# A change to a kernel

A Trainium2 kernel in raw Bass. Each change is traced through the code before it is run; then its result is given, and at the end why.

## The inputs

From the reference program:

~~~python
kernel_name = 'mk_metaformer_d1_conv_nchw128_r2_7d71d3'
_drawn_inputs = setup_inputs
def setup_inputs(seed: int=0):
    np.random.seed(seed)
    _w = jnp.asarray
    def _rec_inputs():
        import jax
        import jax.numpy as jnp
        _gk = jax.random.key(seed)
        x = 7.22e-05 + 1 * jax.random.normal(jax.random.fold_in(_gk, 1), (16, 64, 32, 32), jnp.float32)
        return x
    x = _rec_inputs()
    def _L0_conv_setup():
        import jax, jax.numpy as jnp
        import numpy as np
        from jax import lax
        def _conv2d_nchw(x, w, pad_h):
            return lax.conv_general_dilated(x, w, window_strides=(1, 1), padding=((pad_h, pad_h), (0, 0)), dimension_numbers=('NCHW', 'OIHW', 'NCHW'))
        key = jax.random.key(seed)
        ks = jax.random.split(key, 7)
        B, C, S, W = (16, 64, 32, 32)
        NH = 64
        return {'image': jax.random.normal(ks[0], (B, C, S, W), dtype=jnp.float32), 'w_itos': jax.random.normal(ks[1], (4 * NH, C, 3, 1), dtype=jnp.float32) * 0.05, 'b_itos': jax.random.normal(ks[2], (4 * NH,), dtype=jnp.float32) * 0.05, 'w_stos': jax.random.normal(ks[3], (4 * NH, NH, 3, 1), dtype=jnp.float32) * 0.05, 'b_stos': jax.random.normal(ks[4], (4 * NH,), dtype=jnp.float32) * 0.05, 'h0': jax.random.normal(ks[5], (NH, W, 1), dtype=jnp.float32), 'c0': jax.random.normal(ks[6], (NH, W, 1), dtype=jnp.float32)}
    _L0_conv_all = _L0_conv_setup()
    _L0_conv_in = {k: v for k, v in _L0_conv_all.items() if k in ('w_itos', 'b_itos', 'w_stos', 'b_stos', 'h0', 'c0')}
    del _L0_conv_all
    def _L0_ffn_setup():
        import jax, jax.numpy as jnp
        import numpy as np
        B, S, D, E, H, O, K = (256, 1024, 64, 32, 256, 64, 8)
        key = jax.random.key(seed)
        k0, k1, k2, k3 = jax.random.split(key, 4)
        x = jax.random.normal(k0, (B, S, D), dtype=jnp.float32)
        gate_w = jax.random.normal(k1, (E, D), dtype=jnp.float32) * (1.0 / np.sqrt(D))
        gate_b = jnp.zeros((E,), dtype=jnp.float32)
        weight1 = jax.random.uniform(k2, (E, D + 1, H), dtype=jnp.float32, minval=-1.0, maxval=1.0) * (1.0 / np.sqrt(D + 1))
        weight2 = jax.random.uniform(k3, (E, H + 1, O), dtype=jnp.float32, minval=-1.0, maxval=1.0) * (1.0 / np.sqrt(H + 1))
        return {'x': x, 'gate_w': gate_w, 'gate_b': gate_b, 'weight1': weight1, 'weight2': weight2}
    _L0_ffn_all = _L0_ffn_setup()
    _L0_ffn_in = {k: v for k, v in _L0_ffn_all.items() if k in ('gate_w', 'gate_b', 'weight1', 'weight2')}
    del _L0_ffn_all
    return {'x': x, 'L0_conv_w_itos': _L0_conv_in['w_itos'], 'L0_conv_b_itos': _L0_conv_in['b_itos'], 'L0_conv_w_stos': _L0_conv_in['w_stos'], 'L0_conv_b_stos': _L0_conv_in['b_stos'], 'L0_conv_h0': _L0_conv_in['h0'], 'L0_conv_c0': _L0_conv_in['c0'], 'L0_ffn_gate_w': _L0_ffn_in['gate_w'], 'L0_ffn_gate_b': _L0_ffn_in['gate_b'], 'L0_ffn_weight1': _L0_ffn_in['weight1'], 'L0_ffn_weight2': _L0_ffn_in['weight2']}
def setup_inputs(seed=0):
    import zlib
    import numpy as np
    out = dict(_drawn_inputs(seed))
    spreads = {'L0_ffn_gate_b': (0.0, 0.1)}
    factors = {'L0_conv_b_stos': 3.137,
     'L0_ffn_gate_w': 8.0,
     'L0_ffn_weight1': 8.0,
     'L0_ffn_weight2': 8.0}
    for name, (base, spread) in spreads.items():
        noise = np.random.default_rng([zlib.crc32(name.encode()), seed]).standard_normal(out[name].shape)
        drawn = base * np.exp(spread * noise) if base else spread * noise
        out[name] = jnp.asarray(drawn.astype(out[name].dtype))
    for name, factor in factors.items():
        out[name] = (out[name] * factor).astype(out[name].dtype)
    return out
~~~

## The kernel

This version passes the check below. Parts that the changes do not touch are left out, as marked.

~~~python
from contextlib import ExitStack
import concourse.bass as bass
from concourse import mybir
F32 = mybir.dt.float32
F16 = mybir.dt.float16
ACT = mybir.ActivationFunctionType
ALU = mybir.AluOpType
AX = mybir.AxisListType
B, C, S, W = 16, 64, 32, 32
E, K, H = 32, 8, 256
NB = B // 2
COLS = NB * W
RT = 4
TOK = RT * W
NT = S // RT
NG = NB // 2
QUAD = 4
# ... lines 18 to 26 stand in the diff
    def shift(self, d):
        p = self.par + d
        return Tile(self.n + d, self.half + p // 2, p % 2)
def known(v):
    return isinstance(v, int)
def wait(eng, sem, value):
    if not known(value) or value > 0:
        eng.wait_ge(sem, value)
def metaformer(nc, x, w_itos, b_itos, w_stos, b_stos, h0, c0, gate_w, gate_b, w1, w2, out, scratch0, scratch1):
    ctx = ExitStack()
    with ctx:
        def sb(name, shape, dt=F32):
            return ctx.enter_context(nc.sbuf_tensor(name, shape, dt))
        def sem(name):
            return ctx.enter_context(nc.semaphore(name))
# ... lines 42 to 50 stand in the diff
        gw_mean = sb("gw_mean", [2 * E, 1])
        gw = sb("gw", [128, 2 * E])
        gbias = sb("gbias", [128, 1])
        pow_exp = sb("pow_exp", [128, B])
        w1s = sb("w1s", [C + 1, E, H])
# ... lines 56 to 74 stand in the diff
        th_g = sb("th_g", [128, COLS])
        h32 = sb("h32", [128, 2, COLS])
        cell = sb("cell", [128, 2, COLS])
# ... lines 78 to 84 stand in the diff
        r1 = sb("r1", [128, B])
        r1t = sb("r1t", [B, TOK])
        rfs = sb("rfs", [128, NT, B])
        rbf = sb("rbf", [128, NG, TOK])
        lgr = sb("lgr", [128, NG, TOK])
# ... lines 90 to 95 left out
        rsum = sb("rsum", [128, NG])
        pooled = sg_o[:, :].rearrange("p (g c) -> p g c", c=C)
# ... lines 98 to 112 stand in the diff
        ps_lg, ps_r = psum[6], psum[7]
        PICK_BANKS = psum[4:6] + psum[0:2]
        HID_BANKS = psum[0:2] + psum[4:6]
        HT_BANKS = psum[2:4] + psum[6:8]
        Y_BANKS = psum[4:8]
        s_const = sem("s_const")
# ... lines 119 to 126 left out
        s_lgr = sem("s_lgr")
        s_rsum = sem("s_rsum")
        s_wstep = sem("s_wstep")
        s_wt = sem("s_wt")
        s_whi = sem("s_whi")
        s_wlo = sem("s_wlo")
# ... lines 133 to 140 stand in the diff
        s_r0 = sem("s_r0")
        s_r0t = sem("s_r0t")
        s_r0c = sem("s_r0c")
        s_scr0 = sem("s_scr0")
        s_rb = sem("s_rb")
        s_xr = sem("s_xr")
        s_xhi = sem("s_xhi")
        s_xlo = sem("s_xlo")
        s_stk = sem("s_stk")
        s_conv = sem("s_conv")
        s_gof = sem("s_gof")
        s_gig = sem("s_gig")
# ... lines 153 to 160 left out
        s_x1 = sem("s_x1")
        s_x1f = sem("s_x1f")
        s_ft = sem("s_ft")
        s_xtok = sem("s_xtok")
        s_bn1 = sem("s_bn1")
        s_fin1 = sem("s_fin1")
        s_r1 = sem("s_r1")
        s_rfs = sem("s_rfs")
        s_r1t = sem("s_r1t")
        s_r1c = sem("s_r1c")
        s_scr1 = sem("s_scr1")
        s_rbf = sem("s_rbf")
        s_lg = sem("s_lg")
        s_lgm = sem("s_lgm")
# ... lines 175 to 194 left out
        s_y = sem("s_y")
        s_ye = sem("s_ye")
# ... lines 197 to 203 stand in the diff
            return slice(C * h, C * h + C)
        def lo_rows(h):
            return slice(C * (1 - h), C * (1 - h) + C)
# ... lines 207 to 271 stand in the diff
                q.dma_start(cell[half(h), 0, :].rearrange("p (b w) -> p b w", w=W),
                            c0.rearrange("c w one -> c one w").to_broadcast([C, NB, W])).then_inc(s_init, DMA)
# ... lines 274 to 293 stand in the diff
                phase(t.shift(1))
            phase(t7, last=True)
            keep_x1(t7)
            spread_r1(t7)
            for b in range(NB):
                q.wait_ge(s_ye, 2 * b + 2)
                for h in range(2):
                    q.dma_start(out_cm[h, :, b, :], y[half(h), b % 2, :]).then_inc(s_out[b % 2], DMA)
            for p in range(2):
                q.wait_ge(s_out[p], DMA * NB)
        @block.gpsimd
        def _(p):
            p.memset(gw_rows[:, :], 0.0).then_inc(s_zero, 1)
            p.memset(ident[:, :], 0.0).then_inc(s_const, 1)
            p.wait_ge(s_const, 1)
            p.affine_select(out=ident[:, :], in_=ident[:, :], compare_op=ALU.not_equal, fill=1.0,
                            base=0, pattern=[[-1, 128]], channel_multiplier=1).then_inc(s_const, 1)
            p.memset(pow_exp[:, :], -0.5).then_inc(s_const, 1)
# ... lines 312 to 362 stand in the diff
                phase(t)
                phase(t.shift(1))
            phase(t7, last=True)
            rsqrt1(t7)
            scale_logits(t7)
        @block.scalar
        def _(a):
            def row_scale_parts(t):
                a.wait_ge(s_xr, t.n + 1)
                wait(a, s_stk, DMA * NSTK * t.n)
                a.activation(x_hi[:, :, :], xr[:, :, :, :].rearrange("p s b w -> p s (b w)"), ACT.Copy) \
                    .then_inc(s_xhi, 1)
# ... lines 375 to 379 left out
            def step(t, i):
                n, par = RT * t.n + i, i % 2
                a.wait_ge(s_gof, n + 1)
                wait(a, s_h32, n)
                a.activation(sg_o[:, :], ps_of[par][:, 0:COLS], ACT.Sigmoid, bias=bias[:, 3:4]).then_inc(s_so, 1)
                wait(a, s_cell, n)
                a.activation(sg_f[:, :], ps_of[par][:, COLS:2 * COLS], ACT.Sigmoid, bias=bias[:, 2:3]) \
                    .then_inc(s_sf, 1)
                a.wait_ge(s_h32, n + 1)
                hi_part(n, par, 1 - par)
                a.wait_ge(s_gig, n + 1)
                a.activation(sg_i[:, :], ps_ig[par][:, 0:COLS], ACT.Sigmoid, bias=bias[:, 0:1]).then_inc(s_ig, 1)
                a.activation(th_g[:, :], ps_ig[par][:, COLS:2 * COLS], ACT.Tanh, bias=bias[:, 1:2]) \
                    .then_inc(s_ig, 1)
            def keep_tokens(t):
                for k in range(2):
                    a.wait_ge(s_ft, 2 * t.n + k + 1)
                    a.activation(xtok[:, bass.ds(t.n, 1), 8 * k:8 * k + 8, :].rearrange("p t b c -> p t (b c)"),
# ... lines 398 to 422 stand in the diff
            a.wait_ge(s_wbias, 1)
            phase(t0, first=True)
            with a.Fori(0, (NT - 2) // 2) as k:
                t = Tile(2 * k + 1, k, 1)
                phase(t)
                phase(t.shift(1))
            phase(t7, last=True)
            keep_tokens(t7)
            keep_logits(t7)
            for g in range(NG):
                a.wait_ge(s_sub, 2 * g + 2)
                tokens = lg[:, g, :, :].rearrange("p t k -> p (t k)")
# ... lines 435 to 439 left out
            a.activation(pool_t[0:C, :, 0:B], psum[3][0:C, :].rearrange("p (i e) -> p e i", e=E), ACT.Copy) \
                .then_inc(s_pot, 1)
            for k in range(4):
                a.wait_ge(s_hid, k + 1)
                a.activation(hid[:, 2 * k:2 * k + 2, :].rearrange("p q h -> p (q h)"), HID_BANKS[k][:, :], ACT.Gelu) \
# ... lines 445 to 453 stand in the diff
                v.scalar_tensor_tensor(var[:, 2, :], var[:, 0, :], 0.25, var[:, 0, :], ALU.mult, ALU.mult) \
                    .then_inc(s_fin, 1)
                v.scalar_tensor_tensor(var[:, 3, :], st[:, :, 5], 1.0 / C, var[:, 1, :], ALU.mult, ALU.add) \
# ... lines 457 to 481 stand in the diff
                v.tensor_tensor(x_lo[:, :, :], xr[:, :, :, :].rearrange("p s b w -> p s (b w)"), x_hi[:, :, :],
                                ALU.subtract).then_inc(s_xlo, 1)
            def lo_part(n, slot, par):
                for h in range(2):
                    v.wait_ge(s_hhi, 2 * (n + 1) + h + 1)
# ... lines 487 to 492 stand in the diff
                wait(v, s_cell, n)
                if not (known(t.n) and n < 2):
                    v.wait_ge(s_x1, n - 1)
                v.tensor_tensor(h32[:, par, :], cell[:, par, :], sg_o[:, :], ALU.mult).then_inc(s_h32, 1)
                lo_part(n, par, 1 - par)
                v.wait_ge(s_sf, n + 1)
                v.tensor_tensor(fc[:, :], sg_f[:, :], cell[:, par, :], ALU.mult).then_inc(s_prod, 1)
                v.wait_ge(s_ig, 2 * n + 2)
                v.tensor_tensor(ig[:, :], sg_i[:, :], th_g[:, :], ALU.mult).then_inc(s_prod, 1)
# ... lines 502 to 540 stand in the diff
                                AX.X, ALU.add).then_inc(s_wstep, 1)
# ... lines 542 to 562 stand in the diff
            v.wait_ge(s_gws, 2)
            v.tensor_scalar(gw_mean[:, :], gw_mean[:, :], 1.0 / C, None, ALU.mult).then_inc(s_gws, 1)
            v.wait_ge(s_gws, 3)
            for h in range(2):
                blk = gw_rows[E * h:E * h + E, C * h:C * h + C]
                v.tensor_scalar(blk, blk, gw_mean[E * h:E * h + E, :], None, ALU.subtract).then_inc(s_gws, 1)
            v.wait_ge(s_gwt, 1)
            v.tensor_copy(bias[:, :], ps_lg[:, 448:452]).then_inc(s_wbias, 1)
            v.tensor_copy(gw[:, :], ps_lg[:, 256:256 + 2 * E]).then_inc(s_gwc, 1)
# ... lines 572 to 579 stand in the diff
                t = Tile(2 * k + 1, k, 1)
                phase(t)
                phase(t.shift(1))
            phase(t7, last=True)
# ... lines 584 to 644 left out
            v.tensor_tensor(o_blk[:, :, :, :],
                            psum[1][:, 0:NG * C].rearrange("p (g c) -> p g c", c=C).unsqueeze(2)
                            .to_broadcast([128, NG, 2, C]),
                            rmask[:, :, :].unsqueeze(3).to_broadcast([128, NG, 2, C]), ALU.mult).then_inc(s_ob, 1)
            for n in range(2 * NB):
                b, k = n // 2, n % 2
                v.wait_ge(s_y, n + 1)
# ... lines 652 to 658 stand in the diff
                return pe.transpose(out_, in_, ident[0:rows, 0:rows])
            def conv_rows(t, i):
                n, par = RT * t.n + i, i % 2
                if i == 0:
                    pe.wait_ge(s_stk, DMA * NSTK * (t.n + 1))
                if not (known(t.n) and n < 2):
                    pe.wait_ge(s_ig, 2 * (n - 1))
# ... lines 666 to 718 stand in the diff
                                        x1t[:, t.par, 2 * g + j, :], start=g == 0, stop=g == NG - 1)
# ... lines 720 to 765 stand in the diff
            with pe.Fori(0, (NT - 2) // 2) as k:
                t = Tile(2 * k + 1, k, 1)
                phase(t)
                phase(t.shift(1))
# ... lines 770 to 773 left out
            def turn_picks(g):
                pe.wait_ge(s_pick, g + 1)
                wait(pe, s_ptm, 2 * (g - 1))
                for k in range(2):
                    for m in range(4):
                        ins = turn(PICK_BANKS[2 * (g % 2) + k][:, 128 * m:128 * m + 128], lg[:, g, 4 * k + m, :], 128)
                    ins.then_inc(s_pt, 1)
            def pool(g):
                pe.wait_ge(s_ptm, 2 * g + 2)
                for m in range(NT):
                    for k in range(QUAD):
                        ins = pe.matmul(psum[2][E * k:E * k + E, C * g:C * g + C], pick_t[:, g % 2, m, E * k:E * k + E],
# ... lines 786 to 821 left out
            for g in range(NG):
                ins = turn(psum[1][:, C * g:C * g + C],
# ... lines 824 to 835 left out
def kernel(**inputs):
# ... lines 837 to 840 left out
    arrays, args = {}, []
    for name in _INS:
        a = np.ascontiguousarray(inputs[name])
# ... lines 844 to 850 stand in the diff
~~~

## The check

Each version is built for the chip and then run in the instruction-level simulator with its race detector on. The run must end, and the outputs must be finite and agree with the reference within bounds. A version can fail by a data race, a semaphore race, a deadlock, NaN or inf, wrong values, a read of memory that it has not written, or a refusal by the build. The simulator fills memory that was never written with NaN and refuses most reads of bytes that still belong to an earlier tile.

## Change 1, to the kernel above

~~~diff
--- before.py
+++ after.py
@@ -18,9 +18,13 @@
 GATES = 4 * C
 GATE_ORDER = (3, 2, 0, 1)
 PAD = W + 2
+W_STACKS = ((0, 0, 0), (0, 1, 1), (1, 0, 0), (1, 1, 1), (1, 2, 2), (0, 0, 1), (1, 0, 1))
+X_PARTS, H_PARTS, X_PAIR, H_PAIR = (0, 1), (2, 3, 4), 5, 6
 EPS_CONV, EPS_FFN = 1e-6, 1e-5
 DMA = 16
 BN = 6
+X_LOADS = ((0, 1), (1, 2), (2, 4), (4, 8))
+AHEAD = 4
 class Tile:
     def __init__(self, n, half, par):
         self.n, self.half, self.par = n, half, par
@@ -42,9 +46,9 @@
         ident = sb("ident", [128, 128])
         w_rows = sb("w_rows", [128, 2, 2, 3 * C])
         w_mean = sb("w_mean", [128, 2, 2])
-        w_stack = sb("w_stack", [128, 2, 5, 128])
-        w_hi = sb("w_hi", [128, 5, GATES], F16)
-        w_lo = sb("w_lo", [128, 5, GATES], F16)
+        w_stack = sb("w_stack", [128, 2, len(W_STACKS), 128])
+        w_hi = sb("w_hi", [128, len(W_STACKS), GATES], F16)
+        w_lo = sb("w_lo", [128, len(W_STACKS), GATES], F16)
         b_rows = sb("b_rows", [4, 2, 2 * C])
         bias = sb("bias", [128, 4])
         gw_rows = sb("gw_rows", [2 * E, 2 * C])
@@ -56,19 +60,21 @@
         w2s = sb("w2s", [128, 2, E, C])
         b2_rows = sb("b2_rows", [E, C])
         b2 = sb("b2", [C, E])
-        xin = sb("xin", [128, 2, NB, TOK])
-        xres = sb("xres", [128, 2, NB, TOK])
+        xc = sb("xc", [128, NB, NT, TOK])
         st0 = sb("st0", [128, B, BN])
         v0 = sb("v0", [128, 4, B])
         r0 = sb("r0", [128, B])
-        r0t = sb("r0t", [B, TOK])
+        r0t = sb("r0t", [B, 2, TOK])
         rb_xr = sb("rb_xr", [128, 2, NB * TOK])
         rb = rb_xr[:, 0, :].rearrange("p (b t) -> p b t", b=NB)
         xr = rb_xr[:, 1, :].rearrange("p (s b w) -> p s b w", s=RT, b=NB)
         x_hi = sb("x_hi", [128, RT, COLS], F16)
         x_lo = sb("x_lo", [128, RT, COLS], F16)
-        x_stk = [[sb(f"x_stk{p}{h}", [128, RT, COLS], F16) for h in range(2)] for p in range(2)]
+        x_stks = sb("x_stks", [128, 2, 2, 2, RT * COLS], F16)
+        x_parts = [[x_stks[:, p, h, 0, :].rearrange("p (s c) -> p s c", s=RT) for h in range(2)] for p in range(2)]
+        x_pair = [[x_stks[:, p, h, 1, :].rearrange("p (s c) -> p s c", s=RT) for h in range(2)] for p in range(2)]
         h_stk = [[sb(f"h_stk{p}{h}", [128, NB, PAD], F16) for h in range(2)] for p in range(2)]
+        h_pair = [[sb(f"h_pair{p}{h}", [128, NB, PAD], F16) for h in range(2)] for p in range(2)]
         sg_o = sb("sg_o", [128, COLS])
         sg_f = sb("sg_f", [128, COLS])
         sg_i = sb("sg_i", [128, COLS])
@@ -78,7 +84,6 @@
         fc = sb("fc", [128, COLS])
         ig = sb("ig", [128, COLS])
         x1t = sb("x1t", [128, 2, NB, TOK])
-        x1f = sb("x1f", [128, NB, NT, TOK])
         xtok = sb("xtok", [128, NT, B, C])
         st1 = sb("st1", [128, B, BN])
         v1 = sb("v1", [128, 4, B])
@@ -98,15 +103,16 @@
         pmean = sb("pmean", [128, NG])
         mask = sb("mask", [128, 2])
         rmask = sb("rmask", [128, NG, 2])
-        unpicked = [xin[:, p, :, :].rearrange("p b t -> p (b t)") for p in range(2)]
-        hid = xres[:, :, :, :].rearrange("p a b t -> p (a b t)").rearrange("p (q h) -> p q h", h=H)
+        tail_room = x_stks[:, :, :, :, :].rearrange("p a b c k -> p (a b c k)").bitcast(F32)
+        unpicked = [tail_room[:, NT * TOK * p:NT * TOK * p + NT * TOK] for p in range(2)]
+        y = tail_room[:, 2 * NT * TOK:].rearrange("p (a k) -> p a k", a=2)
+        hid = xtok[:, 0:2, :, :].rearrange("p a b c -> p (a b c)").rearrange("p (q h) -> p q h", h=H)
         hid_t = rb_xr[:, :, :].rearrange("p a (q k j) -> p (a q) k j", k=2, j=128)
         pool_t = w_stack[0:C + 1, :, :, :].rearrange("p a n k -> p (a n k)")[:, 0:2 * B * E] \
             .rearrange("p (e i) -> p e i", e=E)
         o_t = h32[0:C, :, :].rearrange("p a (i e) -> p (a i) e", e=E)
         o_blk = cell[:, :, :].rearrange("p a (g h c) -> p (a g) h c", h=2, c=C)
         pick_t = x1t[:, :, :, :]
-        y = xin[:, :, :, :].rearrange("p a b t -> p a (b t)")
         psum = [ctx.enter_context(nc.psum_tensor(f"ps{i}", [128, 512], F32)) for i in range(8)]
         ps_of, ps_ig = psum[0:2], psum[2:4]
         ps_t = psum[4:6]
@@ -133,8 +139,8 @@
         s_w12 = sem("s_w12")
         s_zero = sem("s_zero")
         s_init = sem("s_init")
-        s_xin = [sem(f"s_xin{p}") for p in range(2)]
-        s_xres = [sem(f"s_xres{p}") for p in range(2)]
+        s_x = [sem(f"s_xload{n}") for n in range(len(X_LOADS))]
+        s_hpair = sem("s_hpair")
         s_p0t = sem("s_p0t")
         s_bn0 = sem("s_bn0")
         s_fin0 = sem("s_fin0")
@@ -197,7 +203,7 @@
         s_out = [sem(f"s_out{p}") for p in range(2)]
         x_cm = x.rearrange("(a b) c s w -> a c b (s w)", a=2)
         out_cm = out.rearrange("(a b) c s w -> a c b (s w)", a=2)
-        NSTK = 4
+        NSTK = 10
         def half(h):
             return slice(C * h, C * h + C)
         def hi_rows(h):
@@ -207,65 +213,67 @@
         block = ctx.enter_context(nc.Block())
         @block.sync
         def _(q):
-            def load_xin(t):
-                if not (known(t.n) and t.n < 2):
-                    q.wait_ge(s_xr, t.n - 1)
-                for h in range(2):
-                    q.dma_start(xin[half(h), t.par, :, :], x_cm[h, :, :, bass.ds(t.n * TOK, TOK)]) \
-                        .then_inc(s_xin[t.par], DMA)
-            def load_xres(t):
-                if not (known(t.n) and t.n < 2):
-                    q.wait_ge(s_x1, RT * (t.n - 1))
-                for h in range(2):
-                    q.dma_start(xres[half(h), t.par, :, :], x_cm[h, :, :, bass.ds(t.n * TOK, TOK)]) \
-                        .then_inc(s_xres[t.par], DMA)
+            def store_r0(n):
+                q.wait_ge(s_r0c, n + 1)
+                if n:
+                    q.wait_ge(s_scr0, DMA * n)
+                q.dma_start(scratch0[n], r0t[:, n % 2, :]).then_inc(s_scr0, DMA)
             def spread_r0(t):
-                q.wait_ge(s_r0c, t.n + 1)
-                q.dma_start(scratch0[:, :], r0t[:, :]).then_inc(s_scr0, DMA)
-                q.wait_ge(s_scr0, DMA * (t.n + 1))
-                wait(q, s_xr, t.n)
+                if known(t.n):
+                    q.wait_ge(s_scr0, DMA * (t.n + 1))
                 for h in range(2):
                     q.dma_start(rb[half(h), :, :],
-                                scratch0.rearrange("(b h) t -> h b t", h=2)[h].partition_broadcast(C)) \
+                                scratch0[bass.ds(t.n, 1)].rearrange("n (b h) t -> h (n b) t", h=2)[h]
+                                .partition_broadcast(C)) \
                         .then_inc(s_rb, DMA)
             def stack_x(t):
                 q.wait_ge(s_xlo, t.n + 1)
                 if not (known(t.n) and t.n < 1):
                     q.wait_ge(s_conv, RT * t.n - 3)
                 for h in range(2):
-                    stk = x_stk[t.par][h]
-                    q.dma_start(stk[0:C, :, :], x_hi[half(h), :, :]).then_inc(s_stk, DMA)
-                    q.dma_start(stk[C:2 * C, :, :], x_lo[half(h), :, :]).then_inc(s_stk, DMA)
+                    parts, pair, below = x_parts[t.par][h], x_pair[t.par][h], x_pair[1 - t.par][h]
+                    q.dma_start(parts[0:C, :, :], x_hi[half(h), :, :]).then_inc(s_stk, DMA)
+                    q.dma_start(parts[C:2 * C, :, :], x_lo[half(h), :, :]).then_inc(s_stk, DMA)
+                    q.dma_start(pair[0:C, 1:RT, :], x_hi[half(h), 0:RT - 1, :]).then_inc(s_stk, DMA)
+                    q.dma_start(pair[C:2 * C, :, :], x_hi[half(h), :, :]).then_inc(s_stk, DMA)
+                    q.dma_start(below[0:C, 0:1, :], x_hi[half(h), RT - 1:RT, :]).then_inc(s_stk, DMA)
             def spread_r1(t):
                 q.wait_ge(s_r1c, t.n + 1)
                 q.dma_start(scratch1[:, :], r1t[:, :]).then_inc(s_scr1, DMA)
                 q.wait_ge(s_scr1, DMA * (t.n + 1))
-                wait(q, s_lgm, t.n)
                 r_g = scratch1.rearrange("(g q) t -> q g t", q=QUAD)
                 for k in range(QUAD):
                     q.dma_start(rbf[E * k:E * k + E, :, :], r_g[k].partition_broadcast(E)).then_inc(s_rbf, DMA)
             def keep_x1(t):
                 q.wait_ge(s_x1, RT * (t.n + 1))
-                q.dma_start(x1f[:, :, bass.ds(t.n, 1), :], x1t[:, t.par, :, :].unsqueeze(2)).then_inc(s_x1f, DMA)
+                q.dma_start(xc[:, :, bass.ds(t.n, 1), :], x1t[:, t.par, :, :].unsqueeze(2)).then_inc(s_x1f, DMA)
             def phase(t, first=False, last=False):
                 if not last:
-                    if not first:
-                        load_xin(t.shift(1))
-                    load_xres(t.shift(1))
+                    spread_r0(t.shift(1))
+                if first:
+                    for n in range(AHEAD, AHEAD + 2):
+                        store_r0(n)
                 if not first:
                     keep_x1(t.shift(-1))
                 if not last:
-                    spread_r0(t.shift(1))
                     stack_x(t.shift(1))
+                if first:
+                    for n in range(AHEAD + 2, NT):
+                        store_r0(n)
                 if not first:
                     spread_r1(t.shift(-1))
             t0, t7 = Tile(0, 0, 0), Tile(NT - 1, (NT - 1) // 2, 1)
-            load_xin(t0)
+            def load_x(k):
+                a, b = X_LOADS[k]
+                for h in range(2):
+                    q.dma_start(xc[half(h), :, a:b, :], x_cm[h, :, :, a * TOK:b * TOK]
+                                .rearrange("c b (n t) -> c b n t", t=TOK)).then_inc(s_x[k], DMA)
+            load_x(0)
             for a in range(2):
                 for n, w in enumerate((w_itos, w_stos)):
                     q.dma_start(w_rows[:, a, n, :], w[128 * a:128 * a + 128].rearrange("o c k one -> o (c k one)")) \
                         .then_inc(s_wld, DMA)
-            load_xin(t0.shift(1))
+            load_x(1)
             for h in range(2):
                 q.dma_start(h32[half(h), 1, :].rearrange("p (b w) -> p b w", w=W),
                             h0.rearrange("c w one -> c one w").to_broadcast([C, NB, W])).then_inc(s_init, DMA)
@@ -274,20 +282,27 @@
             for h in range(2):
                 for n, b in enumerate((b_itos, b_stos)):
                     q.dma_start(b_rows[:, n, half(h)], b.rearrange("(g c) -> g c", c=C)).then_inc(s_wld2, DMA)
+            load_x(2)
             q.wait_ge(s_zero, 1)
             for h in range(2):
                 q.dma_start(gw_rows[E * h:E * h + E, C * h:C * h + C], gate_w).then_inc(s_wld2, DMA)
             for k in range(QUAD):
                 q.dma_start(gbias[E * k:E * k + E, :], gate_b.unsqueeze(1)).then_inc(s_wld2, DMA)
-            load_xres(t0)
             q.dma_start(b2_rows[:, :], w2[:, H, :]).then_inc(s_wld2, DMA)
+            store_r0(0)
             spread_r0(t0)
+            load_x(3)
+            for n in range(1, AHEAD - 1):
+                store_r0(n)
             stack_x(t0)
+            for n in range(AHEAD - 1, AHEAD):
+                store_r0(n)
             phase(t0, first=True)
             q.dma_start(w1s[:, :, :], w1.rearrange("e k h -> k e h")).then_inc(s_w12, DMA)
             for k in range(2):
                 q.dma_start(w2s[:, k, :, :], w2[:, 128 * k:128 * k + 128, :].rearrange("e k o -> k e o")) \
                     .then_inc(s_w12, DMA)
+            q.wait_ge(s_scr0, DMA * NT)
             with q.Fori(0, (NT - 2) // 2) as k:
                 t = Tile(2 * k + 1, k, 1)
                 phase(t)
@@ -312,51 +327,58 @@
             for par in range(2):
                 for h in range(2):
                     p.memset(h_stk[par][h][:, :, :], 0.0).then_inc(s_const, 1)
+                    p.memset(h_pair[par][h][:, :, :], 0.0).then_inc(s_const, 1)
             for h in range(2):
-                p.memset(x_stk[1][h][:, RT - 1, :], 0.0).then_inc(s_const, 1)
-            def rsqrt0(t):
-                p.wait_ge(s_fin0, 5 * (t.n + 1))
-                wait(p, s_r0t, t.n)
+                p.memset(x_parts[1][h][:, RT - 1, :], 0.0).then_inc(s_const, 1)
+                p.memset(x_pair[0][h][0:C, 0, :], 0.0).then_inc(s_const, 1)
+            p.wait_ge(s_const, 15)
+            def rsqrt0(n):
+                p.wait_ge(s_fin0, 5 * (n + 1))
+                wait(p, s_r0t, n)
                 p.tensor_tensor(r0[:, :], v0[:, 1, :], pow_exp[:, :], ALU.pow).then_inc(s_r0, 1)
             def rsqrt1(t):
                 p.wait_ge(s_fin1, 5 * (t.n + 1))
-                wait(p, s_r1t, t.n)
-                wait(p, s_rfs, t.n)
                 p.tensor_tensor(r1[:, :], v1[:, 1, :], pow_exp[:, :], ALU.pow).then_inc(s_r1, 1)
             def residual(t, i):
                 n = RT * t.n + i
-                if i == 0:
-                    p.wait_ge(s_xres[t.par], 2 * DMA * (t.half + 1))
-                    if not (known(t.n) and t.n < 2):
-                        p.wait_ge(s_x1f, DMA * (t.n - 1))
-                        p.wait_ge(s_lg, t.n - 1)
                 p.wait_ge(s_h32, n + 1)
                 rows = slice(W * i, W * i + W)
-                p.tensor_tensor(x1t[:, t.par, :, rows], xres[:, t.par, :, rows],
-                                h32[:, i % 2, :].rearrange("p (b w) -> p b w", w=W), ALU.add).then_inc(s_x1, 1)
+                p.tensor_tensor(x1t[:, t.par, :, rows].unsqueeze(2), xc[:, :, bass.ds(t.n, 1), rows],
+                                h32[:, i % 2, :].rearrange("p (b w) -> p b w", w=W).unsqueeze(2), ALU.add) \
+                    .then_inc(s_x1, 1)
             def scale_logits(t):
                 p.wait_ge(s_lgr, t.n + 1)
                 p.wait_ge(s_rbf, QUAD * DMA * (t.n + 1))
                 p.tensor_tensor(lg[:, :, bass.ds(t.n, 1), :], lgr[:, :, :].unsqueeze(2), rbf[:, :, :].unsqueeze(2),
                                 ALU.mult).then_inc(s_lgm, 1)
+            def scale_rows(t, before, skip):
+                p.wait_ge(s_rb, 2 * DMA * (t.n + 1))
+                wait(p, s_xlo, t.n)
+                order = "p b n (s w) -> p (n s) b w"
+                p.tensor_tensor(xr[:, :, :, :], xc[:, :, skip:, :][:, :, bass.ds(before, 1), :].rearrange(order, w=W),
+                                rb[:, :, :].rearrange("p b (s w) -> p s b w", w=W), ALU.mult).then_inc(s_xr, 1)
             def phase(t, first=False, last=False):
-                residual(t, 0)
-                if not last:
-                    rsqrt0(t.shift(1))
-                residual(t, 1)
-                residual(t, 2)
+                for i in range(RT):
+                    residual(t, i)
+                    if i == 0 and not last:
+                        scale_rows(t.shift(1), t.n, 1)
+                    if first and AHEAD + i < NT:
+                        rsqrt0(AHEAD + i)
+                    if i == 1 and not first:
+                        rsqrt1(t.shift(-1))
                 if not first:
-                    rsqrt1(t.shift(-1))
-                residual(t, 3)
-                if not first:
+                    p.wait_ge(s_x1f, DMA * t.n)
                     scale_logits(t.shift(-1))
             t0, t7 = Tile(0, 0, 0), Tile(NT - 1, (NT - 1) // 2, 1)
-            rsqrt0(t0)
-            p.wait_ge(s_wt, 5)
+            rsqrt0(0)
+            p.wait_ge(s_wt, len(W_STACKS))
             p.memset(pool_t[:, :, :], 0.0).then_inc(s_const2, 1)
             p.wait_ge(s_const2, 1)
             p.memset(pool_t[C:C + 1, :, :], 1.0).then_inc(s_const2, 1)
             p.wait_ge(s_const2, 2)
+            scale_rows(t0, 0, 0)
+            for n in range(1, AHEAD):
+                rsqrt0(n)
             phase(t0, first=True)
             with p.Fori(0, (NT - 2) // 2) as k:
                 t = Tile(2 * k + 1, k, 1)
@@ -398,25 +420,24 @@
                                  ps_t[k][:, :].unsqueeze(1), ACT.Copy).then_inc(s_xtok, 1)
             def keep_logits(t):
                 a.wait_ge(s_lg, t.n + 1)
-                wait(a, s_lgm, t.n)
                 a.activation(lgr[:, :, :].rearrange("p g t -> p (g t)"), ps_lg[:, :], ACT.Copy).then_inc(s_lgr, 1)
             def phase(t, first=False, last=False):
                 step(t, 0)
-                step(t, 1)
                 if not first:
                     keep_tokens(t.shift(-1))
+                step(t, 1)
+                if not last:
+                    row_scale_parts(t.shift(1))
                 step(t, 2)
                 if not first:
                     keep_logits(t.shift(-1))
-                if not last:
-                    row_scale_parts(t.shift(1))
                 step(t, 3)
-            for n in range(5):
-                a.wait_ge(s_wt, min(n // 2 * 2 + 2, 5))
-                a.activation(w_hi[:, n, :], psum[4 + n // 2][:, GATES * (n % 2):GATES * (n % 2) + GATES], ACT.Copy) \
+            for n in range(len(W_STACKS)):
+                a.wait_ge(s_wt, min(n // 2 * 2 + 2, len(W_STACKS)))
+                a.activation(w_hi[:, n, :], psum[n // 2][:, GATES * (n % 2):GATES * (n % 2) + GATES], ACT.Copy) \
                     .then_inc(s_whi, 1)
             a.wait_ge(s_init, 4 * DMA)
-            a.wait_ge(s_const, 7)
+            a.wait_ge(s_const, 11)
             hi_part(-1, 1, 0)
             t0, t7 = Tile(0, 0, 0), Tile(NT - 1, (NT - 1) // 2, 1)
             row_scale_parts(t0)
@@ -445,9 +466,8 @@
                     .then_inc(s_gelu, 1)
         @block.vector
         def _(v):
-            def variances(t, st, var, s_bn, count, s_fin, s_r, eps):
+            def variances(t, st, var, s_bn, count, s_fin, eps):
                 v.wait_ge(s_bn, count)
-                wait(v, s_r, t.n)
                 v.tensor_tensor(var[:, 0, :], st[:, :, 1], st[:, :, 4], ALU.subtract).then_inc(s_fin, 1)
                 v.tensor_scalar(var[:, 1, :], st[:, :, 2], 1.0 / C, eps, ALU.mult, ALU.add).then_inc(s_fin, 1)
                 v.wait_ge(s_fin, 5 * t.n + 2)
@@ -457,25 +477,19 @@
                     .then_inc(s_fin, 1)
                 v.wait_ge(s_fin, 5 * t.n + 4)
                 v.tensor_tensor(var[:, 1, :], var[:, 2, :], var[:, 3, :], ALU.add).then_inc(s_fin, 1)
-            def stats0(t):
-                wait(v, s_fin0, 5 * t.n)
+            def stats0(n):
+                t = Tile(n, n // 2, n % 2)
+                wait(v, s_r0, n)
                 for k in range(2):
                     v.wait_ge(s_p0t, 2 * t.n + k + 1)
                     for b in range(8):
                         ins = v.bn_stats(st0[:, 8 * k + b, :], ps_t[k][:, C * b:C * b + C])
                     ins.then_inc(s_bn0, 1)
-                variances(t, st0, v0, s_bn0, 2 * t.n + 2, s_fin0, s_r0, EPS_CONV)
-            def keep_r0t(t):
-                v.wait_ge(s_r0t, t.n + 1)
-                wait(v, s_scr0, DMA * t.n)
-                v.tensor_copy(r0t[:, :], ps_r[0:B, 0:TOK]).then_inc(s_r0c, 1)
-            def scale_rows(t):
-                v.wait_ge(s_rb, 2 * DMA * (t.n + 1))
-                wait(v, s_xhi, t.n)
-                wait(v, s_xlo, t.n)
-                order = "p b (s w) -> p s b w"
-                v.tensor_tensor(xr[:, :, :, :], xin[:, t.par, :, :].rearrange(order, w=W),
-                                rb[:, :, :].rearrange(order, w=W), ALU.mult).then_inc(s_xr, 1)
+                variances(t, st0, v0, s_bn0, 2 * t.n + 2, s_fin0, EPS_CONV)
+            def keep_r0t(n):
+                v.wait_ge(s_r0t, n + 1)
+                wait(v, s_scr0, DMA * (n - 1))
+                v.tensor_copy(r0t[:, n % 2, :], ps_r[0:B, 0:TOK]).then_inc(s_r0c, 1)
             def lo_rows_of_x(t):
                 v.wait_ge(s_xhi, t.n + 1)
                 wait(v, s_stk, DMA * NSTK * t.n)
@@ -487,6 +501,10 @@
                     v.tensor_tensor(h_stk[par][h][lo_rows(h), :, 1:W + 1],
                                     h32[half(h), slot, :].rearrange("p (b w) -> p b w", w=W),
                                     h_stk[par][h][hi_rows(h), :, 1:W + 1], ALU.subtract).then_inc(s_hlo, 1)
+                for h in range(2):
+                    hi = h_stk[par][h][hi_rows(h), :, 1:W + 1]
+                    v.tensor_copy(h_pair[par][h][0:C, :, 1:W + 1], hi).then_inc(s_hpair, 1)
+                    v.tensor_copy(h_pair[par][h][C:2 * C, :, 0:W], hi).then_inc(s_hpair, 1)
             def step(t, i):
                 n, par = RT * t.n + i, i % 2
                 v.wait_ge(s_so, n + 1)
@@ -502,39 +520,36 @@
                 v.wait_ge(s_prod, 2 * n + 2)
                 v.tensor_tensor(cell[:, 1 - par, :], fc[:, :], ig[:, :], ALU.add).then_inc(s_cell, 1)
             def stats1(t):
-                wait(v, s_fin1, 5 * t.n)
                 v.wait_ge(s_xtok, 2 * t.n + 2)
                 for b in range(B):
                     ins = v.bn_stats(st1[:, b, :], xtok[:, bass.ds(t.n, 1), b, :].rearrange("p t c -> p (t c)"))
                 ins.then_inc(s_bn1, 1)
-                variances(t, st1, v1, s_bn1, t.n + 1, s_fin1, s_r1, EPS_FFN)
+                variances(t, st1, v1, s_bn1, t.n + 1, s_fin1, EPS_FFN)
             def keep_r1(t):
                 v.wait_ge(s_r1, t.n + 1)
                 v.tensor_copy(rfs[:, bass.ds(t.n, 1), :], r1[:, :].unsqueeze(1)).then_inc(s_rfs, 1)
                 v.wait_ge(s_r1t, t.n + 1)
-                wait(v, s_scr1, DMA * t.n)
                 v.tensor_copy(r1t[:, :], ps_r[0:B, 0:TOK]).then_inc(s_r1c, 1)
             def phase(t, first=False, last=False):
-                step(t, 0)
-                if not last:
-                    stats0(t.shift(1))
-                step(t, 1)
-                if not last:
-                    keep_r0t(t.shift(1))
-                if not first:
-                    stats1(t.shift(-1))
-                step(t, 2)
-                if not last:
-                    scale_rows(t.shift(1))
-                if not first:
-                    keep_r1(t.shift(-1))
-                if not last:
-                    lo_rows_of_x(t.shift(1))
-                step(t, 3)
+                for i in range(RT):
+                    step(t, i)
+                    if first and AHEAD + i < NT:
+                        stats0(AHEAD + i)
+                    if first:
+                        keep_r0t(AHEAD + i - 1)
+                    if i == 0 and not first:
+                        stats1(t.shift(-1))
+                    if i == 1 and not last:
+                        lo_rows_of_x(t.shift(1))
+                    if i == 2 and not first:
+                        keep_r1(t.shift(-1))
+                if first:
+                    keep_r0t(NT - 1)
             t0, t7 = Tile(0, 0, 0), Tile(NT - 1, (NT - 1) // 2, 1)
             for k in range(QUAD):
                 for h in range(2):
                     v.memset(mask[E * k:E * k + E, h:h + 1], float(k % 2 == h)).then_inc(s_mask, 1)
+            stats0(0)
             v.wait_ge(s_wld, 4 * DMA)
             for m in range(2):
                 v.tensor_reduce(w_mean[:, m, :], w_rows[:, m, 0, :].rearrange("p (c k) -> p k c", k=3)[:, 0:2, :],
@@ -542,21 +557,23 @@
             v.wait_ge(s_wstep, 2)
             v.tensor_scalar(w_mean[:, :, :], w_mean[:, :, :], 1.0 / C, None, ALU.mult).then_inc(s_wstep, 1)
             v.wait_ge(s_wstep, 3)
-            for n in range(5):
-                src, tap = (0, n) if n < 2 else (1, n - 2)
+            for n, (src, *taps) in enumerate(W_STACKS):
                 for m in range(2):
-                    rows = w_rows[:, m, src, :].rearrange("p (c k) -> p k c", k=3)[:, tap:tap + 1, :] \
-                        .to_broadcast([128, 2, C])
-                    dst = w_stack[:, m, n, :].rearrange("p (d c) -> p d c", d=2)
-                    if src == 0:
-                        v.tensor_scalar(dst, rows, w_mean[:, m, tap:tap + 1], None, ALU.subtract).then_inc(s_wstep, 1)
-                    else:
-                        v.tensor_copy(dst, rows).then_inc(s_wstep, 1)
-            for n in range(5):
-                v.wait_ge(s_whi, min(n // 2 * 2 + 2, 5))
-                v.tensor_tensor(w_lo[:, n, :], psum[4 + n // 2][:, GATES * (n % 2):GATES * (n % 2) + GATES],
+                    for d, tap in enumerate(taps):
+                        rows = w_rows[:, m, src, tap:3 * C:3]
+                        dst = w_stack[:, m, n, C * d:C * d + C]
+                        if src == 0:
+                            v.tensor_scalar(dst, rows, w_mean[:, m, tap:tap + 1], None, ALU.subtract) \
+                                .then_inc(s_wstep, 1)
+                        else:
+                            v.tensor_copy(dst, rows).then_inc(s_wstep, 1)
+            for n in range(len(W_STACKS)):
+                v.wait_ge(s_whi, min(n // 2 * 2 + 2, len(W_STACKS)))
+                v.tensor_tensor(w_lo[:, n, :], psum[n // 2][:, GATES * (n % 2):GATES * (n % 2) + GATES],
                                 w_hi[:, n, :], ALU.subtract).then_inc(s_wlo, 1)
-            stats0(t0)
+            stats0(1)
+            keep_r0t(0)
+            stats0(2)
             v.wait_ge(s_wld2, (4 + 2 + QUAD + 1) * DMA)
             v.tensor_tensor(b_rows[:, 0, :], b_rows[:, 0, :], b_rows[:, 1, :], ALU.add).then_inc(s_gws, 1)
             v.tensor_reduce(gw_mean[:, :], gw_rows[:, :], AX.X, ALU.add).then_inc(s_gws, 1)
@@ -572,8 +589,9 @@
             v.tensor_copy(b2[:, :], ps_lg[0:C, 384:384 + E]).then_inc(s_gwc, 1)
             v.wait_ge(s_init, 4 * DMA)
             lo_part(-1, 1, 0)
-            keep_r0t(t0)
-            scale_rows(t0)
+            keep_r0t(1)
+            stats0(3)
+            keep_r0t(2)
             lo_rows_of_x(t0)
             phase(t0, first=True)
             with v.Fori(0, (NT - 2) // 2) as k:
@@ -652,7 +670,7 @@
                 if b >= 2 and k == 0:
                     v.wait_ge(s_out[b % 2], 2 * DMA * (b // 2))
                 v.tensor_tensor(y[:, b % 2, 512 * k:512 * k + 512], Y_BANKS[n % 4][:, :],
-                                x1f[:, b, 4 * k:4 * k + 4, :].rearrange("p t k -> p (t k)"), ALU.add).then_inc(s_ye, 1)
+                                xc[:, b, 4 * k:4 * k + 4, :].rearrange("p t k -> p (t k)"), ALU.add).then_inc(s_ye, 1)
         @block.tensor
         def _(pe):
             def turn(out_, in_, rows):
@@ -666,53 +684,50 @@
                 for gate in range(4):
                     bank = (ps_of, ps_ig)[gate // 2][par]
                     cols = slice(COLS * (gate % 2), COLS * (gate % 2) + COLS)
-                    first = gate % 2 == 0
-                    for tap in range(2):
-                        before = i + tap == 0
-                        row = (i + tap - 1) % RT
-                        for w in (w_hi, w_lo):
-                            for h in range(2):
-                                x_rows = x_stk[1 - t.par if before else t.par][h]
-                                ins = pe.matmul(bank[half(h), cols], w[:, tap, C * GATE_ORDER[gate]:][:, 0:C],
-                                                x_rows[:, row, :], start=first, stop=False)
-                            first = False
+                    gate_w = slice(C * GATE_ORDER[gate], C * GATE_ORDER[gate] + C)
+                    above = x_parts[1 - t.par if i == 0 else t.par]
+                    for m, (w, stack, row) in enumerate(((w_hi[:, X_PARTS[0], gate_w], above, (i - 1) % RT),
+                                                         (w_hi[:, X_PARTS[1], gate_w], x_parts[t.par], i),
+                                                         (w_lo[:, X_PAIR, gate_w], x_pair[t.par], i))):
+                        for h in range(2):
+                            ins = pe.matmul(bank[half(h), cols], w, stack[h][:, row, :],
+                                            start=gate % 2 == 0 and m == 0, stop=False)
                 ins.then_inc(s_conv, 1)
             def conv_state(t, i):
                 n, par = RT * t.n + i, i % 2
                 pe.wait_ge(s_hlo, 2 * n + 2)
-                for gate in range(4):
-                    bank = (ps_of, ps_ig)[gate // 2][par]
-                    cols = slice(COLS * (gate % 2), COLS * (gate % 2) + COLS)
-                    for tap in range(3):
-                        for w in (w_hi, w_lo):
+                for pair in range(2):
+                    bank = (ps_of, ps_ig)[pair][par]
+                    for m, (w, stack, tap) in enumerate([(w_hi, h_stk, 0), (w_hi, h_stk, 1), (w_hi, h_stk, 2),
+                                                         (w_lo, h_stk, 2), (w_lo, h_pair, 0)]):
+                        n_stack = H_PAIR if m == 4 else H_PARTS[tap]
+                        if m == 4 and pair == 0:
+                            pe.wait_ge(s_hpair, 4 * n + 4)
+                        for gate in (2 * pair, 2 * pair + 1):
+                            cols = slice(COLS * (gate % 2), COLS * (gate % 2) + COLS)
                             for h in range(2):
-                                ins = pe.matmul(bank[half(h), cols], w[:, 2 + tap, C * GATE_ORDER[gate]:][:, 0:C],
-                                                h_stk[par][h][:, :, tap:tap + W], start=False,
-                                                stop=gate % 2 == 1 and tap == 2 and w is w_lo)
-                    if gate == 1:
-                        ins.then_inc(s_gof, 1)
-                ins.then_inc(s_gig, 1)
-            def turn_in(t):
-                pe.wait_ge(s_xin[t.par], 2 * DMA * (t.half + 1))
+                                ins = pe.matmul(bank[half(h), cols], w[:, n_stack, C * GATE_ORDER[gate]:][:, 0:C],
+                                                stack[par][h][:, :, tap:tap + W], start=False,
+                                                stop=m == 4 and gate % 2 == 1)
+                    ins.then_inc((s_gof, s_gig)[pair], 1)
+            def turn_in(n):
+                pe.wait_ge(s_x[[n < b for _, b in X_LOADS].index(True)], 2 * DMA)
                 for k in range(2):
+                    wait(pe, s_bn0, 2 * (n - 1) + k + 1)
                     for b in range(4):
-                        ins = turn(ps_t[k][:, 128 * b:128 * b + 128], xin[:, t.par, 4 * k + b, :], 128)
+                        ins = turn(ps_t[k][:, 128 * b:128 * b + 128], xc[:, 4 * k + b, n, :], 128)
                     ins.then_inc(s_p0t, 1)
-            def turn_r0(t):
-                pe.wait_ge(s_r0, t.n + 1)
+            def turn_r0(n):
+                pe.wait_ge(s_r0, n + 1)
+                wait(pe, s_r0c, n)
                 turn(ps_r[0:B, 0:TOK], r0[:, :], 128).then_inc(s_r0t, 1)
             def turn_x1(t):
                 pe.wait_ge(s_x1, RT * (t.n + 1))
                 for k in range(2):
-                    if known(t.n) and t.n > NT - 3:
-                        pe.wait_ge(s_xtok, 2 * (t.n - 1) + k + 1)
-                    else:
-                        pe.wait_ge(s_bn0, 2 * (t.n + 2) + k + 1)
                     for b in range(4):
                         ins = turn(ps_t[k][:, 128 * b:128 * b + 128], x1t[:, t.par, 4 * k + b, :], 128)
                     ins.then_inc(s_ft, 1)
             def logits(t):
-                wait(pe, s_lgr, t.n)
                 for g in range(NG):
                     for j in range(2):
                         ins = pe.matmul(ps_lg[C * j:C * j + C, TOK * g:TOK * g + TOK], gw[:, :],
@@ -720,46 +735,46 @@
                 ins.then_inc(s_lg, 1)
             def turn_r1(t):
                 pe.wait_ge(s_r1, t.n + 1)
-                if known(t.n) and t.n > NT - 3:
-                    wait(pe, s_r1c, t.n)
-                else:
-                    pe.wait_ge(s_r0c, t.n + 3)
                 turn(ps_r[0:B, 0:TOK], r1[:, :], 128).then_inc(s_r1t, 1)
             def phase(t, first=False, last=False):
-                conv_state(t, 0)
-                if not last:
-                    turn_in(t.shift(1))
-                conv_rows(t, 1)
-                conv_state(t, 1)
-                if not first:
-                    turn_x1(t.shift(-1))
-                conv_rows(t, 2)
-                if not last:
-                    turn_r0(t.shift(1))
-                conv_state(t, 2)
-                if not first:
-                    logits(t.shift(-1))
-                conv_rows(t, 3)
-                if not first:
-                    turn_r1(t.shift(-1))
-                conv_state(t, 3)
-                if not last:
-                    conv_rows(t.shift(1), 0)
+                for i in range(RT):
+                    conv_state(t, i)
+                    if first and AHEAD + i < NT:
+                        turn_in(AHEAD + i)
+                    if i == 0 and not first:
+                        turn_x1(t.shift(-1))
+                    if i == 1 and not first:
+                        logits(t.shift(-1))
+                    if i < RT - 1:
+                        conv_rows(t, i + 1)
+                    elif not last:
+                        conv_rows(t.shift(1), 0)
+                    if first:
+                        turn_r0(AHEAD + i - 1)
+                    if i == 2 and not first:
+                        turn_r1(t.shift(-1))
+                if first:
+                    turn_r0(NT - 1)
             t0, t7 = Tile(0, 0, 0), Tile(NT - 1, (NT - 1) // 2, 1)
-            pe.wait_ge(s_const, 9)
-            for n in range(5):
-                pe.wait_ge(s_wstep, 3 + 2 * n + 2)
+            pe.wait_ge(s_const, 2)
+            turn_in(0)
+            for n in range(len(W_STACKS)):
+                pe.wait_ge(s_wstep, 3 + 4 * (n + 1))
                 for m in range(2):
-                    ins = turn(psum[4 + n // 2][:, GATES * (n % 2) + 128 * m:][:, 0:128], w_stack[:, m, n, :], 128)
+                    ins = turn(psum[n // 2][:, GATES * (n % 2) + 128 * m:][:, 0:128], w_stack[:, m, n, :], 128)
                 ins.then_inc(s_wt, 1)
-            pe.wait_ge(s_wlo, 4)
-            turn_in(t0)
-            pe.wait_ge(s_wlo, 5)
+            turn_in(1)
+            turn_r0(0)
+            turn_in(2)
             pe.wait_ge(s_gws, 5)
             turn(ps_lg[:, 256:256 + 2 * E], gw_rows[:, :], 2 * E)
             turn(ps_lg[0:C, 384:384 + E], b2_rows[:, :], E)
             turn(ps_lg[:, 448:452], b_rows[:, 0, :], 4).then_inc(s_gwt, 1)
-            turn_r0(t0)
+            turn_r0(1)
+            turn_in(3)
+            turn_r0(2)
+            pe.wait_ge(s_const, 15)
+            pe.wait_ge(s_wlo, len(W_STACKS))
             conv_rows(t0, 0)
             pe.wait_ge(s_gwc, 2)
             phase(t0, first=True)
@@ -844,7 +859,8 @@
         arrays[f"in_{name}"] = a
         args.append(nc.dram_tensor(f"in_{name}", a.shape, F32, kind="ExternalInput").ap())
     args.append(nc.dram_tensor("out", (B, C, S, W), F32, kind="ExternalOutput").ap())
-    args += [nc.dram_tensor(f"scratch{k}", (B, TOK), F32, kind="Internal").ap() for k in range(2)]
+    args.append(nc.dram_tensor("scratch0", (NT, B, TOK), F32, kind="Internal").ap())
+    args.append(nc.dram_tensor("scratch1", (B, TOK), F32, kind="Internal").ap())
     metaformer(nc, *args)
     got = run_bass_kernel_spmd(nc, [arrays], core_ids=[0])
     return got.results[0]["out"]
~~~

### Trace

1. The diff in order.
- Constants: seven `W_STACKS`, `X_LOADS`, `AHEAD = 4`.
- Buffers: `w_stack`, `w_hi`, `w_lo` grow to 7. `xin`, `xres` and `x1f` become one `xc` [128, 8, 8, 128]. `r0t` gets two slots. `x_stks` and `h_pair` are new.
- Aliases: `unpicked` and `y` move to `x_stks`, `hid` to `xtok`.
- Semaphores: `s_x[k]` and `s_hpair`, with `NSTK = 10`.
- Sync: all row statistics of x go to `scratch0[n]`; `stack_x` issues ten DMAs; the waits on `s_xr` and `s_lgm` go.
- GpSimd: takes `scale_rows`; several waits go.
- Scalar: reordered, loses `s_lgm`. Weight banks become `psum[0:4]`.
- Vector: runs `stats0` ahead, writes `h_pair`, loses `s_scr1`, `s_r1` and `s_fin1` waits.
- Tensor: new matmul grouping; `turn_x1`, `logits` and `turn_r1` lose waits.

2. Sizes. `x_stks` has 8*1024 fp16 = 4096 fp32 words. `unpicked` takes 2*1024 and `y` the other 2048. `hid` is 2*1024 = 8*256. `pool_t` needs 1024 of 1792. Growth per partition: 2048 + 2048 + 512 + 8192 + 2176 bytes. Loss is 16384, since `xc` replaces `x1f` at equal size. The net is -1408 bytes, so space is no issue.

3. Is the arithmetic still the convolution? Stacks 0 and 1 hold taps 0 and 1 twice, against [x_hi; x_lo] at rows i-1 and i. Stack 5 holds taps 0 and 1, and its `w_lo` meets `x_pair` = [x_hi row i-1; x_hi row i]. For the state, `h_pair[0:C]` sits at columns 1..32 and `[C:2C]` at 0..31. Read from column 0 they give h[w-1] and h[w], which are taps 0 and 1. Tap 2 uses `w_lo` with `h_stk`. The slice `tap:3*C:3` counts 64 for taps 0, 1 and 2. Only w_lo*lo terms are dropped, which are tiny.

4. PSUM flags. `start` is set for the even gate with m == 0, once per half, in different quadrants. The odd gate finds its bits clear and overwrites. `conv_state` then adds with `start=False`. As the Trainium skill's PSUM page says, clearing covers a bank times the written quadrants, and no second clear falls inside a group.

5. `x_pair` row 0. `stack_x(t)` writes `below`, the pair of tile t-1, row 0. Could `conv_rows(t-1, 0)` still be reading it? `q.wait_ge(s_conv, RT * t.n - 3)` is exactly the count after that call: 1 for t=1, 5 for t=2. The same count covers row 3 of the older `x_parts`. Tile 0 gets its zeros from the memset, and PE waits `s_const` 15. The count is 3 + 8 + 4 = 15; Scalar's 11 covers the `h_stk` and `h_pair` memsets. Ten DMAs match `NSTK`.

6. Weight preparation. `s_wstep` is 3 + 4(n+1), with four copies per n. Scalar waits for both transposes of a bank, Vector for both Scalar copies; n=6 waits 7. Before `conv_rows(t0, 0)` PE waits `s_wlo` 7, so banks 0 to 3 are free. `turn_in(0)` uses banks 4 and 5, and `s_const` 2 covers the identity.

7. Prologue by hand, looking for a cycle.
- Vector `stats0(0)`, weights, `stats0(1)` (r0 >= 1), `keep_r0t(0)`.
- Sync `store_r0(0)`, `spread_r0(t0)`; GpSimd `scale_rows(t0)`, then `rsqrt0(1)`. This frees `stats0(2)`, which needs r0 >= 2.
- PE has done `turn_in(2)` before waiting `s_gws` 5. `turn_r0(1)`, `turn_in(3)`, `turn_r0(2)` meet `keep_r0t(1)`, `stats0(3)`, `keep_r0t(2)`.
- `store_r0(1)` and `(2)` precede `stack_x(t0)`, and `lo_rows_of_x(t0)` follows `keep_r0t(2)`. No cycle.

8. Phase 0. `keep_r0t(3)` at i=0 feeds `store_r0(3)`, then `spread_r0(t1)` and `scale_rows(t1)`, then `rsqrt0(4)`, `stats0(5)` and `keep_r0t(4)`. `store_r0(5)` needs `keep_r0t(5)` at i=2, where PE's `turn_r0(5)` follows `conv_rows(t0, 3)`. PE needs tile 1's stack only at `conv_rows(t1, 0)`. `keep_r0t(7)` needs `s_scr0` 96, which is `store_r0(5)`, issued before `stack_x(t1)`. `store_r0(7)` comes last and `s_scr0` reaches 128. All pass.

9. `r0t` slots and the shared semaphore. Each store waits `DMA * n` before issue, so only one is in flight and 16(n-1) identifies store n-2 of the same slot. That excludes mixed counts.

10. `turn_x1` without its wait on banks 4 and 5. In phase 1, is `stats0(7)` finished? Phase 0 on PE ends with `turn_r0(7)`, which needs `s_r0` 8, hence `s_fin0` 40, hence the bn_stats. Later, `keep_tokens(t-2)` precedes Scalar's step 3 of phase t-1, whose `s_so` leads to the `s_hlo` that `conv_state(t, 0)` awaits. For t7, `s_x1` 32 implies the same.

11. `logits` on bank 6: `keep_logits(t-2)` also precedes that Scalar step 3, so the same chain holds. `turn_r1` on bank 7: `s_r1` comes after `stats1`, which Vector runs after `keep_r0t(7)` or the previous `keep_r1`.

12. `r1t`, `rbf`, `scratch1`. `keep_r1(t-1)` waits `s_r1`, set by `rsqrt1` in phase t. GpSimd ran `scale_logits(t-2)` earlier, after `s_rbf` reached its full count, so the DMAs out of `r1t` and `scratch1` had landed. `spread_r1` waits `s_r1c`, which carries the same order for `rbf`. It also holds in phase 7, which has no `lo_rows_of_x`.

13. `lgr`: Scalar's step(t, 2) awaits `s_h32`, whose Vector writer awaits `s_x1` 4t+1. That is `residual(t, 0)`, after `scale_logits(t-2)`.

14. `x1t` reuse in `residual(t, 0)`: phase t-1 ended with `s_x1f` >= 16(t-1) and `s_lgr` t-1, so the DMA, transposes and logits of tile t-2 are done. `xc` tile t is overwritten only after `s_x1` 4(t+1); residual reads of loaded data follow from `s_rb`, which descends from `s_x`. `scale_rows` indexes `skip:` plus `before` = t.n.

15. `rb` and `xr`. `spread_r0(t+1)` follows `stack_x(t)`, which awaited `s_xlo` t+1; that implies `scale_rows(t)` finished. `xr` is rewritten after `s_xlo`, itself after `s_xhi`. In the loop the missing `s_scr0` wait is covered by `q.wait_ge(s_scr0, DMA * NT)`.

16. `h_pair` reuse: Vector writes slot 1-par after `s_so` n+1, so PE has passed `conv_state(n-1)`. Its source rows were awaited through `s_hhi`, and `s_hpair` 4n+4 matches four copies per call from n=-1. Operands start at partitions 0 or 64, as in `lo_part`'s subtraction.

17. Tail aliases. `hid` overwrites `xtok[0:2]` after `s_hid`, produced by PE after the pooling matmuls. `unpicked` follows the last logits, after all convolution reads and stack DMAs. The tail waits are partly left out and cannot be checked.

18. Weighing. No missing wait survived. The riskiest access is `turn_x1(t0)` into banks 4 and 5 after `stats0(7)`, closed by `pe.wait_ge(s_r0, n + 1)` in `turn_r0(7)`. The residual risk is in left-out tail lines and in view legality (`bitcast`, the `(n b)` merge with n of size 1). The forecast is a pass.

Verdict before the run: it passes the check (chance of passing: 85 in 100).

### Result

The version failed with a data race.

~~~text
RaceCondition: Single-core race (core 0)
READ(lgr) without proper synchronization with prior op WRITE(lgr) which is Activation instruction #233, but this READ is only synchronized with Activation instructions through #225.
Prior Instruction I-828 : ACT Activation wait:S[s_lg]>=8 out=[dt.float32@lgr_set:[[512, 128], [1, 512]]] in=[dt.float32@ps6_set:[[512, 128], [1, 512]], 0, 1, 0] func=ActivationFunctionType.Copy  update:S[s_lgr]++1
Current Instruction I-516 :  PL TensorTensor wait:S[s_rbf]>=448 out=[dt.float32@lg_set+768:[[4096, 128], [1024, 4], [1, 128]]] in=[dt.float32@lgr_set:[[512, 128], [1, 512]], dt.float32@rbf_set:[[512, 128], [1, 512]]] op=AluOpType.mult  update:S[s_lgm]++1
~~~

## Trying a fix

The prior write, I-828, waits for `s_lg` 8, so it is `keep_logits(t7)`. The current read, I-516, waits for `s_rbf` 448 = 4*16*7 and writes `lg` at 768 = 6*128, so it is `scale_logits` of tile 6. GpSimd runs it last in `phase(t7, last=True)`; Scalar may already refill `lgr` for tile 7. The change removed `wait(a, s_lgm, t.n)`. Inside phase t, `step(t, 2)` replaces it through `s_h32` and `s_x1`, as step 13 argues, but `keep_logits(t7)` follows the phases, and `step(t7, 3)` reaches no further than GpSimd's residuals before this read. Scalar needs `s_lgm` 7 there. One wait before the tail call suffices; the calls inside phases keep their chain. `r1`, `r1t`, `rbf` and `scratch1` stay ordered at the tail by `keep_r1` and `rsqrt1(t7)`.

~~~diff
--- before.py
+++ after.py
@@ -450,4 +450,5 @@
             phase(t7, last=True)
             keep_tokens(t7)
+            a.wait_ge(s_lgm, NT - 1)
             keep_logits(t7)
             for g in range(NG):
~~~

Seven `scale_logits` calls raise `s_lgm` to 7, the last being the read in the message; the eighth needs `s_lgr` 8, which follows this wait, so the count is unambiguous. No cycle arises: tile 6's scaling needs `s_lgr` 7, `s_x1f` 112 and `s_rbf` 448, none of which depends on Scalar's tail. No space is added. The remaining risk is a second fault in the left-out tail around the moved aliases, which this race could have hidden. Chance of passing: 86 in 100.

The patched version passed the check.

The run confirms that this wait, alone in the patch, ends the race with no deadlock; the patched version was not run on a chip. The patch cures the fault; the one overlap that it forbids, tile 7's `lgr` copy with tile 6's multiply, is the race itself. The removed line, put back in `keep_logits`, would also serve. At the tail `r1` is ordered by printed lines: `rsqrt1(t7)` follows tile 6's scaling, whose `s_rbf` 448 comes after `keep_r1` of tile 6. That `r1t`, `rbf` and `scratch1` stay ordered there through `keep_r1` rests on left-out Vector lines, so it is only likely.

## Why change 1 failed

Engines run in parallel, and only semaphores order them: the Trainium skill's overview page says so. Before the change, `wait(a, s_lgm, t.n)` protected every call of `keep_logits`, the tail call included.

A chip could be harmed: tile 6's logits in `lg` would be computed from tile 7's `lgr`, all or in part. How often that order occurs on a chip is not run.

The trace in hindsight. Step 13 went wrong. It closed `lgr` with "Scalar's step(t, 2) awaits `s_h32`, whose Vector writer awaits `s_x1` 4t+1". That is right for `keep_logits(t.shift(-1))` inside a phase, but it was taken to cover every call.

The printed tail has `keep_tokens(t7)` and `keep_logits(t7)` after `phase(t7, last=True)`, with no step of a further phase between. Repeating the count there gives `s_x1` 30 through the last step, or likely 32 through `s_lg`, since the PE tail calls are left out. Even 32 counts only up to `residual(t7, 3)`, and the needed read comes after it. GpSimd's order stands in the diff of change 1, and the tail call in the printed kernel.

Step 12's order likely holds for the last `rbf` too, since `rsqrt1(t7)` follows GpSimd's whole last phase; the Vector call that raises `s_r1c` to 8 is left out. Its closing remark names only phase 7, not the tail call. Step 18's "No missing wait survived" falls with step 13. The byte count in step 2 and the semaphore counts in steps 5, 6, 8 and 16 recount correctly.

To carry over. When a buffer-reuse wait is removed because a pipelined phase implies it, recount the implied order at each call site, above all at the drain call after the last phase, where the steps that carried the order no longer run.
